# A change to a kernel

A Trainium2 kernel in Tile for eight cores. Each change is traced through the code before it is run; then its result is given, and at the end why.

## The inputs

From the reference program:

~~~python
kernel_name = 'mk_adaln_d1_jaxref_r4_cea15e'
~~~

The reference program's inputs, by name, type and shape, before any split over the cores:

~~~text
L0_attn_x: bfloat16 [4, 1024, 256]
L0_attn_wq: bfloat16 [256, 256]
L0_attn_wk: bfloat16 [256, 256]
L0_attn_wv: bfloat16 [256, 256]
L0_attn_wo: bfloat16 [256, 256]
L0_ffn_router_w: bfloat16 [256, 8]
L0_ffn_router_b: bfloat16 [8]
L0_ffn_w1: bfloat16 [8, 256, 1024]
L0_ffn_b1: bfloat16 [8, 1024]
L0_ffn_w2: bfloat16 [8, 1024, 256]
L0_ffn_b2: bfloat16 [8, 256]
L0_c: bfloat16 [4, 256]
L0_wmod: bfloat16 [256, 1536]
~~~

## The kernel

This version passes the check below. Parts that the changes do not touch are left out, as marked.

~~~python
import contextlib
from concourse import bass, mybir
from concourse.libnrt import PhysicalAddress
from concourse.replica_groups import logical_to_physical_core_id
from concourse.kernels.custom_comms.operand import get_peer_info
BF = mybir.dt.bfloat16
F32 = mybir.dt.float32
ALU = mybir.AluOpType
ACT = mybir.ActivationFunctionType
AX = mybir.AxisListType
PSUM = bass.MemoryType.PSUM
ENGS = [mybir.EngineType.PE, mybir.EngineType.Activation, mybir.EngineType.DVE, mybir.EngineType.Pool,
        mybir.EngineType.SP]
POOL = [mybir.EngineType.Pool]
GROUP = [list(range(8))]
BIG = 128.0
NT = 8
NO = 4
NH = 8
E = 8
KSEL = 512
ROUNDS = 5
CAP = 96
NRES = 4
def input_shard_spec():
    return {
        "L0_attn_x": (("core_a", "core_b"), None, None),
        "L0_c": (("core_a", "core_b"), None),
        "L0_attn_wq": ("hbm", None),
        "L0_attn_wk": ("hbm", None),
        "L0_attn_wv": ("hbm", None),
    }
def _peer(arm, r):
    phys = logical_to_physical_core_id(arm.logical - arm.logical % 8 + r, arm.node_id_4)
    return PhysicalAddress.from_phys(phys, node_id=arm.node_id_4)
def _ndma(info):
    return bin(info.peer_dma_mask).count("1")
def kernel(tc, ins, outs):
# ... lines 39 to 44 left out
    with contextlib.ExitStack() as st:
        cst = st.enter_context(tc.tile_pool(name="cst", bufs=1))
        wk_ = st.enter_context(tc.tile_pool(name="wk", bufs=2))
        ast = st.enter_context(contextlib.ExitStack())
        atp = ast.enter_context(tc.tile_pool(name="atp", bufs=1))
        wa_ = ast.enter_context(tc.tile_pool(name="wa", bufs=3))
        ep = ast.enter_context(tc.tile_pool(name="ep", bufs=4))
        psA = ast.enter_context(tc.tile_pool(name="psA", bufs=2, space=PSUM))
        def pst():
            return psA.tile([128, 512], F32, name="pt_", tag="t")
        def pstb():
            return psA.tile([128, 1024], BF, name="ptb_", tag="t")
        def psS():
            return psA.tile([128, 2, 512], F32, name="pS", tag="S")
        x_sb = atp.tile([128, NT, 256], BF, name="x_sb", tag="Tx_sb")
        xv = x[0].rearrange("(t p) d -> p t d", p=128)
        wmod = atp.tile([128, 2, 1536], BF, name="wmod")
        cT = atp.tile([128, 2], BF, name="cT")
        wqkv = atp.tile([128, 3, 256], BF, name="wqkv")
        wo = atp.tile([128, 2, 256], BF, name="wo")
        rw = cst.tile([128, 2, 8], BF, name="rw")
        rb = cst.tile([128, 8], BF, name="rb")
        b1n = atp.tile([64, 128], BF, name="b1n")
        b2n = cst.tile([16, 256], BF, name="b2n")
        b2g = cst.tile([16, 2, 256], BF, name="b2g")
        x_own = atp.tile([128, NO, 256], BF, name="x_own")
        wmv = ins["L0_wmod"][:, :].rearrange("(k p) n -> p k n", p=128)
        a.dma_start(out=cT[:], in_=ins["L0_c"][0].rearrange("(k p) -> p k", p=128))
        sy.dma_start(out=wmod[:, :, 0:512], in_=wmv[:, :, 0:512])
        a.dma_start(out=x_sb[:, 0:4, :], in_=xv[:, 0:4, :])
        for i, n in enumerate(("L0_attn_wq", "L0_attn_wk", "L0_attn_wv")):
# ... lines 76 to 90 left out
        w1 = [cst.tile([128, 2, 1024], BF, name=f"w1{e}") for e in range(NRES)]
        w2 = [cst.tile([128, 8, 256], BF, name=f"w2{e}") for e in range(NRES)]
        for e in range(NRES):
            sy.dma_start(out=w1[e][:], in_=ins["L0_ffn_w1"][e].rearrange("(k p) f -> p k f", p=128))
            sy.dma_start(out=w2[e][:], in_=ins["L0_ffn_w2"][e].rearrange("(t p) h -> p t h", p=128))
        def asel(ap, pattern, op, fill, base, cm):
            g.affine_select(out=ap, in_=ap, pattern=pattern, compare_op=op, fill=fill, base=base, channel_multiplier=cm)
        ident = cst.tile([128, 128], BF, name="ident")
        g.memset(ident[:], 0.0)
        asel(ident[:], [[-1, 128]], ALU.not_equal, 1.0, 0, 1)
        eps = cst.tile([128, NT], F32, name="eps")
        v.memset(eps[:], -0.5)
        parc = cst.tile([128, 1], F32, name="parc")
        v.tensor_copy(parc[:], eps[:, bass.ds(par_v, 1)])
        nbig = cst.tile([128, 1], F32, name="nbig")
        v.memset(nbig[:], -BIG)
        zrow = atp.tile([1, 272], BF, name="zrow")
        v.memset(zrow[:], 0.0)
        ones = cst.tile([128, 512], BF, name="ones")
        v.memset(ones[:], 1.0)
        tri = atp.tile([128, 128], BF, name="tri")
        hm = atp.tile([128, NH], BF, name="hm")
        hm2 = atp.tile([128, 4], BF, name="hm2")
        kg = atp.tile([128, 2, 128], BF, name="kg")
        rk = atp.tile([128, 2, 128], BF, name="rk")
        a0g = atp.tile([128, 2, 128], BF, name="a0g")
        hmf = atp.tile([128, NH], F32, name="hmf")
        selM = atp.tile([128, 4, 128], BF, name="selM")
        krow = atp.tile([128, 1], F32, name="krow")
        stri = cst.tile([128, 128], BF, name="stri")
        penF = atp.tile([128, 128], BF, name="penF")
        penD = atp.tile([128, 128], BF, name="penD")
        penN = atp.tile([128, 128], BF, name="penN")
        iota1 = cst.tile([128, 128], BF, name="iota1")
        zsq = atp.tile([128, 128], BF, name="zsq")
        rank = cst.tile([1, 1], mybir.dt.int32, name="rank")
        zidx = atp.tile([128, 128], F32, name="zidx")
        iota16 = cst.tile([128, 16], F32, name="iota16")
        vx = atp.tile([128, NT, NH, 17], BF, name="vx")
        sels = {n: atp.tile([128, 4, 128], BF, name=f"sel{n}") for n in "VKQN"}
# ... lines 131 to 162 left out
        big = cst.tile([128, NO, 8, 256], BF, name="big")
        KT = atp.tile([128, 4, 1024], BF, name="KT", tag="TKT")
        QT = atp.tile([128, 4, 1024], BF, name="QT")
# ... lines 166 to 168 left out
        stt = atp.tile([128, NT, 6], F32, name="stt")
        mv = atp.tile([128, NT, 2], F32, name="mv")
        rstd = atp.tile([128, NT], F32, name="rstd")
        xT = atp.tile([128, 2, 1024], BF, name="xT", tag="TxT")
        def turn(hf):
            pt = psA.tile([128, 2, 1024], BF, name="pT", tag="S")
            for k in range(2):
                for t in range(4):
                    pe.transpose(pt[:, k, t * 128:(t + 1) * 128], x_sb[:, hf * 4 + t, k * 128:(k + 1) * 128], ident[:])
                if k and hf == 0:
                    v.tensor_copy(xT[:, k, 0:512], pt[:, k, 0:512])
                else:
                    a.activation(xT[:, k, hf * 512:(hf + 1) * 512], pt[:, k, 0:512], ACT.Copy)
        def stats(hf):
            tl = range(hf * 4, hf * 4 + 4)
            sl = slice(hf * 4, hf * 4 + 4)
            for t in tl:
                v.bn_stats(stt[:, t, :], x_sb[:, t, :])
                v.bn_aggr(mv[:, t, :], stt[:, t, :])
            v.tensor_scalar(rstd[:, sl], mv[:, sl, 1], 1e-5, None, op0=ALU.add)
            g.tensor_tensor(rstd[:, sl], rstd[:, sl], eps[:, sl], op=ALU.pow)
        modT = atp.tile([128, 10], F32, name="modT")
        sc1 = atp.tile([128, 2], F32, name="sc1")
        scb = atp.tile([128, 2], BF, name="scb")
# ... lines 193 to 196 left out
        def mod_cols(lo, hi):
            p = pst()
            for m in range(lo, hi):
                for k in range(2):
                    pe.matmul(p[:, m:m + 1], wmod[:, k, m * 128:(m + 1) * 128], scb[:, k:k + 1],
                              start=(k == 0), stop=(k == 1))
            v.tensor_copy(modT[:, lo:hi], p[:, lo:hi])
# ... lines 204 to 206 left out
        wT = atp.tile([128, 2, 384], BF, name="wT")
        wf = atp.tile([128, 2, 384], F32, name="wf", tag="Twf")
        wh = atp.tile([128, 2, 2, 384], BF, name="wh", tag="Twh")
        c2b = atp.tile([128, 384], F32, name="c2b")
        mh = atp.tile([128, 4], BF, name="mh")
        ml = atp.tile([128, 4], BF, name="ml")
        for i in range(3):
# ... lines 214 to 216 left out
            a.activation(wT[:, :, i * 128:(i + 1) * 128], pw[:, 0:256].rearrange("p (k n) -> p k n", k=2),
                         ACT.Copy, scale=0.25 if i == 0 else 1.0)
        def mod_rows(w, scale):
            c = slice(2 * w, 2 * w + 2)
            v.tensor_scalar(mh[:, c], modT[:, c], scale, None, op0=ALU.mult)
            v.scalar_tensor_tensor(ml[:, c], modT[:, c], scale, mh[:, c], op0=ALU.mult, op1=ALU.subtract)
            p = pst()
            for k in range(2):
                for hl in range(2):
                    pe.matmul(p[:, 0:384], (mh, ml)[hl][:, 2 * w + k:2 * w + k + 1].broadcast_to([128, 128]), wT[:, k, :],
                              start=(k + hl == 0), stop=(k + hl == 2))
            return p
# ... lines 229 to 236 left out
        sp = atp.tile([128, NT, 256], BF, name="sp")
        sgk = atp.tile([128, NT, 128], BF, name="sgk")
        mkp = atp.tile([128, NT, 24, 16], BF, name="mkp")
        kT = atp.tile([128, 1024], BF, name="kT")
        qT = atp.tile([128, 1024], BF, name="qT")
        skT = atp.tile([128, 1024], BF, name="skT")
        sqT = atp.tile([128, 1024], BF, name="sqT")
        oq = atp.tile([128, 1024], BF, name="oq")
        pmx = atp.tile([128, 1024], BF, name="pmx")
        pmn = atp.tile([128, 1024], BF, name="pmn")
        qm = atp.tile([128, 1024], BF, name="qm", tag="Tqm")
        ZQ = atp.tile([128, 2, 1024], BF, name="ZQ")
        tot0 = atp.tile([128, 2, 1], F32, name="tot0")
        ends_ = atp.tile([128, 2, 2, 4], F32, name="ends")
        over_ = atp.tile([128, 2, 4], BF, name="over")
        flg = atp.tile([1, 65], mybir.dt.int32, name="flg")
        wz = atp.tile([128, NT, NH], F32, name="wz")
        a0m = atp.tile([128, NH, 128], BF, name="a0m", tag="Ta0m")
        kTm = atp.tile([128, NH, 128], BF, name="kTm", tag="TkTm")
        def project(t):
# ... lines 257 to 261 left out
            mx = wa_.tile([128, 24], F32, name="mx")
            aj = wa_.tile([128, 24, 16], F32, name="aj")
            cj = wa_.tile([128, 24, 16], F32, name="cj")
# ... lines 265 to 273 left out
        def features(hf):
# ... lines 275 to 285 left out
            q1 = wa_.tile([128, 512], BF, name="q1", bufs=1)
            q2 = wa_.tile([128, 512], BF, name="q2", bufs=1)
# ... lines 288 to 291 left out
        def keys(hf, b2):
            s_ = slice(hf * 512, hf * 512 + 512)
            p2 = psS() if hf == 0 else None
            for b in (2 * b2, 2 * b2 + 1):
                p = p2[:, b % 2, :] if hf == 0 else pst()[:]
                pe.matmul(p, sels["V"][:, b, :], kT[:, s_], start=True, stop=False)
                pe.matmul(p, sels["K"][:, b, :], skT[:, s_], start=False, stop=True)
                if hf == 1:
                    a.activation(KT[:, b, s_], p, ACT.Identity, bias=krow[:, 0:1])
            if hf == 0:
                a.activation(KT[:, 2 * b2:2 * b2 + 2, s_], p2[:], ACT.Identity, bias=krow[:, 0:1])
        def queries(hf, b2):
            s_ = slice(hf * 512, hf * 512 + 512)
            p2 = psS() if hf == 0 else None
            for b in (2 * b2, 2 * b2 + 1):
                p = p2[:, b % 2, :] if hf == 0 else pst()[:]
                pe.matmul(p, sels["V"][:, b, :], qT[:, s_], start=True, stop=False)
                pe.matmul(p, sels["Q"][:, b, :], sqT[:, s_], start=False, stop=False)
                pe.matmul(p, selM[:, b, :], qm[:, s_], start=False, stop=True)
                if b % 2:
                    v.tensor_copy(QT[:, b, s_], p)
                else:
                    a.activation(QT[:, b, s_], p, ACT.Copy)
        def counts(hf):
# ... lines 316 to 319 left out
            for w in range(2):
                cn = pst()
                for t in range(4):
                    T = hf * 4 + t
# ... lines 324 to 327 left out
                t1 = wa_.tile([128, 512], BF, name=f"t{w}", bufs=1)
                fac = (oq, sqT)[w][:, s_]
                if hf == 0:
                    v.tensor_copy(tot0[:, w, :], cn[:, 511:512])
                    v.tensor_tensor(t1[:], cn[:], fac, op=ALU.mult)
                    if w == 0:
                        a0 = wa_.tile([128, 128], F32, name="a0")
# ... lines 335 to 348 left out
            if hf == 0:
                ok = wa_.tile([128, 128], BF, name="ok")
# ... lines 351 to 379 left out
        def zero_weights(hf):
            p = pst()
            for t in range(4):
                T = hf * 4 + t
                pe.matmul(p[:, t * 8:t * 8 + 8], qm[:, T * 128:(T + 1) * 128], hm[:], start=True, stop=True)
            a.activation(wz[:, hf * 4:hf * 4 + 4, :].rearrange("p t h -> p (t h)"), p[:, 0:32], ACT.Exp, scale=-1.0)
# ... lines 386 to 389 left out
        def pv_fence(hf, T2, first):
            if first:
                pvs[hf, T2] = psA.tile([128, 2, NH, 17], F32, name="pv", tag="v")
            pe.matmul(pvs[hf, T2][:].rearrange("p t h d -> p (t h d)"), zrow[:, 0:128], zrow[:, 0:272], start=first, stop=not first)
        def pv_warm(hf):
            pe.matmul(pvs[hf, 0][:].rearrange("p t h d -> p (t h d)"), zsq[:], kT[:, 0:272], start=False, stop=False)
        def pv_add(hf, T, h, lhs, rhs):
            pe.matmul(pvs[hf, T % 4 // 2][:, T % 2, h, :], lhs, rhs, start=False, stop=False)
        def scores(unit, b):
# ... lines 399 to 409 left out
            et = ep.tile([128, 2, 512], BF, name="et")
            a.activation(et[:, :, 0:n], pS[:, :, 0:n], ACT.Exp, bias=nbig[:, 0:1])
            return et
        def values(hf, unit, b, et):
            for s in range(2):
                c = 0
                for (kb, q0, w) in unit:
                    for i in range(w // 128):
                        pv_add(hf, q0 // 128 + i, 2 * b + s, et[:, s, c + i * 128:c + i * 128 + 128], vx[:, kb, 2 * b + s, :])
                    c += w
        pvc = atp.tile([128, NT, NH, 17], F32, name="pvc")
        def collect(hf):
            for T2 in range(2):
                T_ = slice(hf * 4 + T2 * 2, hf * 4 + T2 * 2 + 2)
                pv_fence(hf, T2, False)
                if hf == 0:
                    v.tensor_copy(pvc[:, T_], pvs[hf, T2][:])
                else:
                    v.tensor_tensor(pvc[:, T_], pvs[hf, T2][:], tzs[:, T_], op=ALU.add)
        def negatives():
            f1 = atp.tile([128, NH, 128], BF, name="f1", tag="Twf")
            mn = atp.tile([128, NH, 128], BF, name="mn", tag="Twh")
            qn = atp.tile([128, 4, 128], BF, name="qn")
            en = atp.tile([128, NH, 128], BF, name="en", tag="Tx_sb")
# ... lines 434 to 471 left out
        att = atp.tile([128, 2, NO, 128], BF, name="att")
        tzs = atp.tile([128, NT, NH, 17], F32, name="tzs", tag="TxT")
        own = atp.tile([128, NO, 128], BF, name="own")
        rcv = atp.tile([128, NO, 128], BF, name="rcv")
        def zeros(Ts):
            zs = {}
            def add(T):
                p = pst()
                for h in range(NH):
                    pe.matmul(p[:, h * 17:h * 17 + 17], zs[T, h // 4][:, h % 4, :], vx[:, 0, h, :], start=True, stop=True)
                v.tensor_tensor(tzs[:, T], p[:, 0:136].rearrange("p (h d) -> p h d", h=NH),
                                wz[:, T, :].unsqueeze(2).broadcast_to([128, NH, 17]), op=ALU.mult)
            for T in Ts:
                c_ = slice(T * 128, T * 128 + 128)
                for gr in range(2):
# ... lines 487 to 490 left out
                    z = wa_.tile([128, 4, 128], BF, name="zs", bufs=4)
# ... lines 492 to 503 left out
        def finish(hf):
            for T2 in range(2):
                s2 = slice(hf * 4 + T2 * 2, hf * 4 + T2 * 2 + 2)
                rec = wa_.tile([128, 2, NH], F32, name="rec")
                v.reciprocal(rec[:], pvc[:, s2, :, 16])
                v.tensor_tensor(att[:, :, hf * 2 + T2, :].rearrange("p t (h d) -> p t h d", d=16), pvc[:, s2, :, 0:16],
                                rec[:].unsqueeze(3).broadcast_to([128, 2, NH, 16]), op=ALU.mult)
        def slow():
            some = nc.values_load(flg[0:1, 64:65], engines=ENGS, min_val=0, max_val=64 * 128)
            sc = atp.tile([128, 2, 1024], F32, name="sc", tag="TKT")
            so, sw = sc[:, 0, :], sc[:, 1, :]
            rel = atp.tile([128, 1024], mybir.dt.int16, name="rel", tag="Ta0m")
            pr = atp.tile([128, 1024], BF, name="pr", tag="TkTm")
            prT = atp.tile([128, 1024], BF, name="prT", tag="Tqm")
            t128 = atp.tile([128, NT], F32, name="t128")
            m8 = atp.tile([128, 8], F32, name="m8")
            nm = atp.tile([128, 1], F32, name="nm")
            qh = atp.tile([128, 128], BF, name="qh")
# ... lines 522 to 526 left out
            with tc.If(some > 0, preferred_fallthrough_block=False):
                with tc.For_i(0, NT, 1) as T:
                    with tc.For_i(0, NH, 1) as h:
                        f = nc.values_load(flg[0:1, bass.ds(T * NH + h, 1)], engines=ENGS, min_val=0, max_val=128)
                        with tc.If(f > 0):
                            v.tensor_scalar(qh[:], qT[:, bass.ds(T * 128, 128)], hmf[:, bass.ds(h, 1)], None, op0=ALU.mult)
                            v.tensor_scalar(so, rel[:], t128[:, bass.ds(T, 1)], -1e30, op0=ALU.is_gt, op1=ALU.mult)
                            for c0 in (0, 512):
                                p = pst()
                                pe.matmul(p[:], qh[:], kT[:, c0:c0 + 512], start=True, stop=True)
                                v.tensor_tensor(so[:, c0:c0 + 512], so[:, c0:c0 + 512], p[:], op=ALU.add)
                            for r in range(8):
                                src = so if r == 0 else sw
                                v.max(out=m8[:], in_=src)
                                v.match_replace(out=sw, in_to_replace=m8[:], in_values=src, imm_value=-3e38)
                                if r == 0:
                                    v.tensor_scalar(nm[:], m8[:, 0:1], -1.0, None, op0=ALU.mult)
                            a.activation(pr[:], so, ACT.Exp, bias=nm[:, 0:1])
                            v.scalar_tensor_tensor(pr[:], sw, -2e38, pr[:], op0=ALU.is_lt, op1=ALU.mult)
                            p = pstb()
                            for kb in range(NT):
                                pe.transpose(p[:, kb * 128:kb * 128 + 128], pr[:, kb * 128:kb * 128 + 128], ident[:])
                            v.tensor_copy(prT[:], p[:])
                            p = pst()
                            for kb in range(NT):
                                pe.matmul(p[:, 0:17], prT[:, kb * 128:kb * 128 + 128], vx[:, kb, bass.ds(h, 1), :].squeeze(1),
# ... lines 553 to 555 left out
        def drain(gen):
            for _ in gen:
                pass
        gbb = cst.tile([128, 256], F32, name="gbb")
        cbb = cst.tile([128, 2, 256], BF, name="cbb")
        b1T = cst.tile([128, 64], F32, name="b1T")
        woT = atp.tile([128, 2, 256], BF, name="woT")
        gsg = atp.tile([128, 4], F32, name="gsg")
        wog = atp.tile([128, 2, 256], BF, name="wog")
        t8 = atp.tile([128, 2, 2, 8], F32, name="t8")
        t8b = atp.tile([128, 2, 2, 2, 8], BF, name="t8b")
        wr = atp.tile([128, 2, 2, 8], BF, name="wr")
        wrf = atp.tile([128, 2, 8], F32, name="wrf")
        rmean = atp.tile([128, 8], F32, name="rmean")
        c2r = atp.tile([128, 8], F32, name="c2r")
        def later_rows():
            v.tensor_scalar(zsq[:], KT[:, 0, 0:128], 0.0, None, op0=ALU.mult)
            mod_cols(4, 10)
            v.scalar_tensor_tensor(rank[:], zsq[0:1, 0:1], 0.0, iota1[0:1, bass.ds(pid_v, 1)], op0=ALU.mult, op1=ALU.add)
            yield
            v.tensor_scalar(modT[:, 8:10], modT[:, 8:10], 1.0, None, op0=ALU.add)
            for j, c in ((0, 8), (1, 6)):
                for k in range(2):
                    v.tensor_scalar(t8[:, j, k, :], rw[:, k, :], modT[:, c + k:c + k + 1], None, op0=ALU.mult)
            v.tensor_copy(t8b[:, 0], t8[:])
            v.tensor_tensor(t8b[:, 1], t8[:], t8b[:, 0], op=ALU.subtract)
            yield
            p = pst()
            for j in range(2):
                for k in range(2):
# ... lines 586 to 588 left out
            v.tensor_tensor(c2r[:], p[:, 8:16], rb[:], op=ALU.add)
            v.tensor_tensor(wrf[:], t8[:, 0], rmean[:].unsqueeze(1).broadcast_to([128, 2, 8]), op=ALU.subtract)
            v.tensor_copy(wr[:, 0], wrf[:])
            v.tensor_tensor(wr[:, 1], wrf[:], wr[:, 0], op=ALU.subtract)
            yield
            v.tensor_scalar(gsg[:, 0:2], modT[:, 4:6], 0.0, 2.0, op0=ALU.is_ge, op1=ALU.mult)
            v.scalar_tensor_tensor(gsg[:, 2:4], modT[:, 4:6], -1.0, modT[:, 4:6], op0=ALU.mult, op1=ALU.max)
            v.tensor_scalar(gsg[:, 2:4], gsg[:, 2:4], 0.25, None, op0=ALU.max)
            v.scalar_tensor_tensor(modT[:, 4:6], gsg[:, 0:2], -1.0, gsg[:, 2:4], op0=ALU.add, op1=ALU.mult)
            p = pstb()
            pe.transpose(p[:, 0:64], b1n[:], ident[0:64, 0:64])
            v.tensor_copy(b1T[:], p[:, 0:64])
            for t in range(2):
                v.tensor_scalar(wog[:, t, :], wo[:, t, :], modT[:, 4 + t:5 + t], None, op0=ALU.mult)
            yield
            p = pstb()
            for ks in range(2):
                for t in range(2):
                    pe.transpose(p[:, (ks * 2 + t) * 128:(ks * 2 + t + 1) * 128], wog[:, t, ks * 128:(ks + 1) * 128], ident[:])
            v.tensor_copy(woT[:].rearrange("p s n -> p (s n)"), p[:, 0:512])
            yield
        def turns(*gens):
            gens = list(gens)
            while gens:
                for gn in list(gens):
                    try:
                        next(gn)
                        yield
                    except StopIteration:
                        gens.remove(gn)
        done = []
        def of_zeros():
            yield from zeros(range(4))
            while 0 not in done:
                yield
            v.tensor_tensor(pvc[:, 0:4], pvc[:, 0:4], tzs[:, 0:4], op=ALU.add)
            finish(0)
            while 1 not in done:
                yield
            yield from zeros(range(4, NT))
        def of_keys(neg):
            yield from neg
            done.append(0)
            yield from overflows(0)
        def of_counts(rows):
            yield from counts(1)
            zero_weights(1)
            done.append(1)
            yield
            for o in range(NO):
                g.tensor_copy(big[:, o], qm[:, 1023:1024].unsqueeze(2).broadcast_to([128, 8, 256]))
            yield from rows
            yield from overflows(1)
# ... lines 642 to 700 left out
        x1 = cst.tile([128, NO, 256], F32, name="x1")
        h2 = cst.tile([128, NO, 256], BF, name="h2")
        scs = cst.tile([128, NO, E], F32, name="scs")
        st2 = atp.tile([128, NO, 6], F32, name="st2")
        mv2 = atp.tile([128, NO, 2], F32, name="mv2")
        rs2 = atp.tile([128, NO], F32, name="rs2")
        lg = atp.tile([128, NO, E], F32, name="lg")
        red = atp.tile([128, NO], F32, name="red")
        a2i = atp.tile([128, E, NO], F32, name="a2i")
        a2o = cst.tile([128, 8, NO], F32, name="a2o")
        with tc.collective(replica_groups=GROUP, shared_outs=[rcv[:]], sems=1, stream="x") as cc:
            for arm in tc.SwitchCoreId(POOL):
# ... lines 713 to 717 left out
                cc.wait_inc(cc.sems[0], _ndma(info), acquire=[rcv[:]])
        v.tensor_copy(own[:], att[:, bass.ds(par_v, 1)].squeeze(1))
        aT = atp.tile([128, 2, NO, 128], BF, name="aT")
        for ks, src in enumerate((own, rcv)):
            p = pstb()
            for o in range(NO):
                pe.transpose(p[:, o * 128:o * 128 + 128], src[:, o, :], ident[:])
            if ks == 0:
                a.activation(aT[:, ks].rearrange("p n i -> p (n i)"), p[:, 0:512], ACT.Copy)
            else:
                a.activation(aT[:, ks, 0:2].rearrange("p n i -> p (n i)"), p[:, 0:256], ACT.Copy)
                v.tensor_copy(aT[:, ks, 2:4].rearrange("p n i -> p (n i)"), p[:, 256:512])
        x1bs = []
        pws = []
        for hf in range(2):
            p = psS()[:, 0, :]
            for n in range(2):
                pe.matmul(p[:, n * 256:(n + 1) * 256], aT[:, 0, hf * 2 + n, :], woT[:, 0, :], start=True, stop=False)
                pe.matmul(p[:, n * 256:(n + 1) * 256], aT[:, 1, hf * 2 + n, :], woT[:, 1, :], start=False, stop=True)
            pws.append(p)
        for hf in range(2):
            o2 = slice(hf * 2, hf * 2 + 2)
            v.tensor_tensor(x1[:, o2, :], pws[hf].rearrange("p (n c) -> p n c", n=2), x_own[:, o2, :], op=ALU.add)
            x1b = wa_.tile([128, 2, 256], BF, name="x1b", bufs=2)
            a.activation(x1b[:], x1[:, o2, :], ACT.Copy)
            x1bs.append(x1b)
        for o in range(NO):
            v.bn_stats(st2[:, o, :], x1[:, o, :])
        for o in range(NO):
            v.bn_aggr(mv2[:, o, :], st2[:, o, :])
        v.tensor_scalar(rs2[:], mv2[:, :, 1], 1e-5, None, op0=ALU.add)
        g.tensor_tensor(rs2[:], rs2[:], eps[:, 0:NO], op=ALU.pow)
        pr_ = pst()
        for hf in range(2):
            p = psA.tile([128, 2, 1024], BF, name="pT", tag="S")[:, 0, :]
            for n in range(2):
                for k in range(2):
                    pe.transpose(p[:, (k * 2 + n) * 128:(k * 2 + n + 1) * 128], x1bs[hf][:, n, k * 128:(k + 1) * 128], ident[:])
            hT = wa_.tile([128, 2, 256], BF, name="hT", bufs=2)
            a.activation(hT[:].rearrange("p k n -> p (k n)"), p[:, 0:512], ACT.Copy)
            for n in range(2):
                o = hf * 2 + n
                for k in range(2):
                    for hl in range(2):
                        pe.matmul(pr_[:, o * 8:o * 8 + 8], hT[:, k, n * 128:(n + 1) * 128], wr[:, hl, k, :], start=(k + hl == 0), stop=(k + hl == 2))
        bc = lambda t: t.unsqueeze(2).broadcast_to([128, NO, E])
        v.tensor_tensor(lg[:], pr_[:, 0:32].rearrange("p (o e) -> p o e", o=NO), bc(rs2[:]), op=ALU.mult)
        v.tensor_tensor(lg[:], lg[:], c2r[:].unsqueeze(1).broadcast_to([128, NO, E]), op=ALU.add)
        v.tensor_reduce(red[:], lg[:], axis=AX.X, op=ALU.max)
        v.tensor_tensor(lg[:], lg[:], bc(red[:]), op=ALU.subtract)
        a.activation(lg[:], lg[:], ACT.Exp)
        v.tensor_reduce(red[:], lg[:], axis=AX.X, op=ALU.add)
        v.reciprocal(red[:], red[:])
        v.tensor_tensor(a2i[:].rearrange("p e o -> p o e"), lg[:], bc(red[:]), op=ALU.mult)
        v.tensor_copy(scs[:], a2i[:].rearrange("p e o -> p o e"))
        with tc.collective(replica_groups=GROUP, shared_outs=[a2o[:]], sems=1, stream="a2a") as cc:
            inc = cc.remote_dma_broadcast_einops(a2o[:], a2i[:], remote_sem=cc.sems[0], rearrange="R p S f -> S p R f")
            cc.wait_inc(cc.sems[0], inc, acquire=[a2o[:]])
        lo_ = cst.tile([128, 1], F32, name="lo_")
        v.tensor_scalar(lo_[:], rs2[:, 0:1], 0.0, None, op0=ALU.mult)
        sv = a2o[:].rearrange("p r f -> p (r f)")
        w = 1.0
        for r in range(ROUNDS):
            w /= 16.0
            th = wk_.tile([128, 16], F32, name="th")
            cm = wk_.tile([128, 16, 32], BF, name="cm")
            ct = wk_.tile([128, 16], BF, name="ct")
            nn = wk_.tile([128, 1], F32, name="nn")
            v.tensor_scalar(th[:], iota16[:], w, lo_[:, 0:1], op0=ALU.mult, op1=ALU.add)
            v.tensor_tensor(cm[:], sv.unsqueeze(1).broadcast_to([128, 16, 32]),
                            th[:].unsqueeze(2).broadcast_to([128, 16, 32]), op=ALU.is_ge)
            with nc.allow_low_precision("counts up to 32 are exact in bf16"):
                v.tensor_reduce(ct[:], cm[:], axis=AX.X, op=ALU.add)
            p = pst()
            pe.matmul(p[:, 0:16], ones[:, 0:128], ct[:], start=True, stop=True)
            v.tensor_scalar(th[:], p[:, 0:16], KSEL - 0.5, 0.0, op0=ALU.is_ge, op1=ALU.add, accum_out=nn[:])
            v.scalar_tensor_tensor(lo_[:], nn[:], w, lo_[:], op0=ALU.mult, op1=ALU.add)
        scl = atp.tile([128, 2], BF, name="scl")
        rsl = atp.tile([128, NO], F32, name="rsl")
        v.scalar_tensor_tensor(scl[:], a2o[:, 0, 0:2], 0.0, scb[:], op0=ALU.mult, op1=ALU.add)
        v.scalar_tensor_tensor(rsl[:], a2o[:, 0, :], 0.0, rs2[:], op0=ALU.mult, op1=ALU.add)
        for part in (3, 4, 5):
            p = psS()[:, 0, :]
            for k in range(2):
                pe.matmul(p[:, 0:256], scl[:, k:k + 1].broadcast_to([128, 128]), wmod[:, k, part * 256:(part + 1) * 256], start=(k == 0), stop=(k == 1))
            if part == 3:
                v.tensor_copy(cbb[:, 0, :], p[:, 0:256])
            elif part == 4:
                v.tensor_scalar(cbb[:, 1, :], p[:, 0:256], 1.0, None, op0=ALU.add)
            else:
                gb1 = wa_.tile([128, 256], F32, name="gb1", bufs=1)
                v.tensor_scalar(gb1[:], p[:, 0:256], 0.0, 2.0, op0=ALU.is_ge, op1=ALU.mult)
                v.tensor_scalar(gbb[:], p[:, 0:256], -1.0, None, op0=ALU.mult)
                v.tensor_tensor(gbb[:], gbb[:], p[:, 0:256], op=ALU.max)
                v.tensor_scalar(gbb[:], gbb[:], 0.25, None, op0=ALU.max)
                v.scalar_tensor_tensor(gbb[:], gb1[:], -1.0, gbb[:], op0=ALU.add, op1=ALU.mult)
        for hf in range(2):
            o2 = slice(hf * 2, hf * 2 + 2)
            xh = wa_.tile([128, 2, 256], BF, name="xh", bufs=1)
            for n in range(2):
                o = hf * 2 + n
                v.tensor_scalar(xh[:, n, :], x1[:, o, :], mv2[:, o, 0:1], rsl[:, o:o + 1], op0=ALU.subtract, op1=ALU.mult)
            g.tensor_tensor(xh[:], xh[:], cbb[:, 1, :].unsqueeze(1).broadcast_to([128, 2, 256]), op=ALU.mult)
            g.tensor_tensor(h2[:, o2, :], xh[:], cbb[:, 0, :].unsqueeze(1).broadcast_to([128, 2, 256]), op=ALU.add)
        ast.close()
        late = st.enter_context(tc.tile_pool(name="late", bufs=1, reuse_waits="tile"))
        for e in range(NRES, E):
            w1.append(late.tile([128, 2, 1024], BF, name=f"w1{e}"))
            w2.append(late.tile([128, 8, 256], BF, name=f"w2{e}"))
            sy.dma_start(out=w1[e][:], in_=ins["L0_ffn_w1"][e].rearrange("(k p) f -> p k f", p=128))
            sy.dma_start(out=w2[e][:], in_=ins["L0_ffn_w2"][e].rearrange("(t p) h -> p t h", p=128))
        msel = late.tile([128, 8, NO], F32, name="msel")
        msk = late.tile([128, E, NO], F32, name="msk")
        slot = late.tile([128, NO, E], F32, name="slot")
        gmb = late.tile([128, NO, E], BF, name="gmb")
        gT = late.tile([16, 2, 128], BF, name="gT")
        with tc.tile_pool(name="ps1", bufs=4, space=PSUM, reuse_waits="tile") as ps:
            hi_ = late.tile([128, 1], F32, name="hi_")
            abv = late.tile([128, 32], BF, name="abv")
            abn = late.tile([128, 1], F32, name="abn")
            abb = late.tile([128, 1], BF, name="abb")
            eq = late.tile([128, 32], BF, name="eq")
            eqs = late.tile([128, 32], BF, name="eqs")
            cum = late.tile([128, 33], BF, name="cum")
            need = late.tile([128, 1], F32, name="need")
            v.tensor_scalar(hi_[:], lo_[:], w, None, op0=ALU.add)
            v.tensor_scalar(abv[:], sv, hi_[:, 0:1], 0.0, op0=ALU.is_ge, op1=ALU.add, accum_out=abn[:])
            v.tensor_scalar(eq[:], sv, lo_[:, 0:1], None, op0=ALU.is_ge)
            v.tensor_copy(abb[:], abn[:])
            wps = ps.tile([128, 512], F32, name="wps", tag="w", bufs=1)
            def warm_on(t, n):
                for _ in range(n):
                    pe.matmul(wps[:, 0:256], ones[:, 0:128], t.unsqueeze(1).broadcast_to([128, 8, 32]), start=True, stop=True)
            warm_on(eq[:], 2)
            perm = lambda t: t.rearrange("p (b s o) -> p b o s", b=4, s=2)
            nat = lambda t: t.rearrange("p (b o s) -> p b o s", b=4, s=2)
            v.tensor_tensor(nat(eqs[:]), perm(eq[:]), perm(abv[:]), op=ALU.subtract)
            v.memset(cum[:, 0:1], 0.0)
            v.tensor_tensor_scan(cum[:, 1:33], eqs[:], eqs[:], 0.0, op0=ALU.add, op1=ALU.bypass)
            p = ps.tile([128, 512], F32, name="pc", tag="t")
# ... lines 858 to 864 left out
            with tc.collective(replica_groups=GROUP, shared_outs=[msk[:]], sems=1, stream="msk") as cc:
                inc = cc.remote_dma_broadcast_einops(msk[:], msel[:], remote_sem=cc.sems[0], rearrange="R p S f -> S p R f")
                cc.wait_inc(cc.sems[0], inc, acquire=[msk[:]])
            b2m = late.tile([16, 2], F32, name="b2m")
            v.tensor_reduce(b2m[:], ident[0:16, 0:16].rearrange("p (t e) -> p t e", t=2), axis=AX.X, op=ALU.add)
            for t2 in range(2):
                v.scalar_tensor_tensor(b2g[:, t2, :], b2n[:], b2m[:, t2:t2 + 1], gbb[0:16, :], op0=ALU.mult, op1=ALU.mult)
            mskb = late.tile([128, NO, E], BF, name="mskb")
            car = late.tile([128, NO, E], BF, name="car")
            v.tensor_copy(mskb[:], msk[:].rearrange("p e o -> p o e"))
# ... lines 875 to 878 left out
            p = ps.tile([128, 512], F32, name="pc", tag="t")
# ... lines 880 to 884 left out
            p = ps.tile([128, 1024], BF, name="pg", tag="t")
            for t2 in range(2):
                pe.transpose(p[0:16, t2 * 128:(t2 + 1) * 128], gmb[:, t2 * 2:t2 * 2 + 2, :].rearrange("p o e -> p (o e)"), ident[:])
            a.activation(gT[:].rearrange("p o i -> p (o i)"), p[0:16, 0:256], ACT.Copy)
            warm_on(car[:].rearrange("p o e -> p (o e)"), 4)
        oh = late.tile([128, NO, E, CAP], BF, name="oh")
        ohg = late.tile([128, NO, E * CAP], BF, name="ohg")
        ohT = late.tile([128, E * CAP // 128, NO, 128], BF, name="ohT")
        iota2 = late.tile([128, CAP], BF, name="iota2")
        g.tensor_copy(iota2[:, 0:CAP - 64], iota1[:, 64:CAP])
        g.tensor_copy(iota2[:, CAP - 64:CAP], iota1[:, 0:64])
        hs = late.tile([128, 2, E, CAP], BF, name="hs")
        eo = late.tile([128, E * CAP // 128, 256], BF, name="eo")
        res = late.tile([128, NO, 256], BF, name="res")
        with (tc.tile_pool(name="psY", bufs=1, space=PSUM, reuse_waits="tile") as psY,
              tc.tile_pool(name="psF", bufs=6, space=PSUM, reuse_waits="tile") as psF,
              tc.tile_pool(name="fp", bufs=3) as fp):
            py = psY.tile([128, 2, 2, 256], F32, name="py")
            def gather(e0, n):
                en = slice(e0, e0 + n)
                for o in range(NO):
                    for e in range(e0, e0 + n):
                        v.tensor_scalar(oh[:, o, e, :], iota1[:, 0:CAP], slot[:, o, e:e + 1], None, op0=ALU.is_equal)
                for k in range(2):
                    p = psF.tile([128, 512], F32, name="ph", tag="t")
                    for o in range(NO):
                        pe.matmul(p[:, 0:n * CAP], h2[:, o, k * 128:(k + 1) * 128],
                                  oh[:, o, en, :].rearrange("p e s -> p (e s)"), start=(o == 0), stop=(o == NO - 1))
                    if n == 4 or k == 0:
                        a.activation(hs[:, k, en, :].rearrange("p e s -> p (e s)"), p[:, 0:n * CAP], ACT.Copy)
                    else:
                        v.tensor_copy(hs[:, k, en, :].rearrange("p e s -> p (e s)"), p[:, 0:n * CAP])
            def gated(e):
                for o in range(NO):
                    g.tensor_scalar(ohg[:, o, e * CAP:(e + 1) * CAP], (iota1, iota2)[e % 2][:, 0:CAP], slot[:, o, e:e + 1],
                                    scs[:, o, e:e + 1], op0=ALU.is_equal, op1=ALU.mult)
            def turned(j):
                p = psF.tile([128, 1024], BF, name="pot", tag="t")
                for o in range(NO):
                    pe.transpose(p[:, o * 128:(o + 1) * 128], ohg[:, o, j * 128:(j + 1) * 128], ident[:])
                a.activation(ohT[:, j].rearrange("p o i -> p (o i)"), p[:, 0:512], ACT.Copy)
            def scatter(j):
                for o in range(NO):
                    pe.matmul(py[:, o // 2, o % 2], ohT[:, j, o, :], eo[:, j, :], start=False,
                              stop=(j == E * CAP // 128 - 1 and o % 2 == 1))
            def expert(e):
                h1 = fp.tile([128, 8, CAP], BF, name="h1")
                for f4 in range(2):
                    p = psF.tile([128, 512], F32, name="pf", tag="t")
                    for fi in range(4):
                        ft = f4 * 4 + fi
                        for k in range(2):
                            pe.matmul(p[:, fi * CAP:(fi + 1) * CAP], w1[e][:, k, ft * 128:(ft + 1) * 128], hs[:, k, e, :],
                                      start=(k == 0), stop=(k == 1))
                    for fi in range(4):
                        ft = f4 * 4 + fi
                        if fi % 2 == 0:
                            a.activation(h1[:, ft, :], p[:, fi * CAP:(fi + 1) * CAP], ACT.Relu,
                                         bias=b1T[:, e * 8 + ft:e * 8 + ft + 1])
                        else:
                            v.tensor_scalar(h1[:, ft, :], p[:, fi * CAP:(fi + 1) * CAP],
                                            b1T[:, e * 8 + ft:e * 8 + ft + 1], 0.0, op0=ALU.add, op1=ALU.max)
                gated(e)
                if e % 4:
                    turned(e // 4 * 3 + e % 4 - 1)
                p = psF.tile([128, 512], F32, name="pe2", tag="t")
                for ft in range(8):
                    pe.matmul(p[0:CAP, 0:256], h1[:, ft, :], w2[e][:, ft, :], start=(ft == 0), stop=(ft == 7))
                at = e * CAP
                for lo, hi in (((0, CAP),) if e % 4 == 0 else ((0, 64), (64, CAP))):
                    d = at + (lo if e % 2 == 0 else (lo + CAP - 64 if lo == 0 else 0))
                    v.tensor_tensor(eo[d % 128:d % 128 + hi - lo, d // 128, :], p[lo:hi, 0:256], gbb[lo:hi, :], op=ALU.mult)
                if e == 0:
                    for t2 in range(2):
                        pe.matmul(py[:, t2].rearrange("p o c -> p (o c)"), gT[:, t2, :], b2g[:].rearrange("p o c -> p (o c)"),
                                  start=True, stop=False)
                for j in late_[e]:
# ... lines 962 to 966 left out
            ovt = late.tile([128, 32], BF, name="ovt")
            ovs = late.tile([128, 1], F32, name="ovs")
            ovb = late.tile([128, 1], BF, name="ovb")
            flx = late.tile([1, 1], mybir.dt.int32, name="flx")
            v.tensor_scalar(ovt[:], oh[:, 3, 3, 0:1].broadcast_to([128, 32]), 0.0, None, op0=ALU.mult)
            v.tensor_tensor(ovt[:], ovt[:], slot[:].rearrange("p o e -> p (o e)"), op=ALU.add)
            v.tensor_scalar(ovt[:], ovt[:], CAP + 0.5, 0.0, op0=ALU.is_gt, op1=ALU.add, accum_out=ovs[:])
            v.tensor_copy(ovb[:], ovs[:])
            p = psF.tile([128, 512], F32, name="pgs", tag="t")
# ... lines 976 to 982 left out
            slx = late.tile([128, NO, E], F32, name="slx")
            y1x = late.tile([128, 256], F32, name="y1x")
            bf_ = big[:].rearrange("p o r c -> p (o r c)")
            cut = lambda lo, a_, b_: bf_[:, lo:lo + a_ * b_].rearrange("p (a b) -> p a b", a=a_)
            w1x, w2x, ohx, hsx = cut(0, 2, 1024), cut(2048, 8, 256), cut(4096, NO, CAP), cut(4608, 2, CAP)
            h1x, eox, ohTx = cut(5120, 8, CAP), bf_[:, 6144:6400], cut(6400, NO, 128)
            v.tensor_copy(slx[:], slot[:])
# ... lines 990 to 992 left out
            with tc.If(extra > 0, preferred_fallthrough_block=False):
                with tc.For_i(1, -(-512 // CAP), 1) as _:
                    v.tensor_scalar(slx[:], slx[:], -float(CAP), None, op0=ALU.add)
                    with tc.For_i(0, E, 1) as ex:
# ... lines 997 to 1000 left out
                        for k in range(2):
                            p = psF.tile([128, 512], F32, name="ph", tag="t")
                            for o in range(NO):
                                pe.matmul(p[:, 0:CAP], h2[:, o, k * 128:(k + 1) * 128], ohx[:, o], start=(o == 0), stop=(o == NO - 1))
                            a.activation(hsx[:, k], p[:, 0:CAP], ACT.Copy)
                        for ft in range(8):
                            p = psF.tile([128, 512], F32, name="pf", tag="t")
                            for k in range(2):
                                pe.matmul(p[:, 0:CAP], w1x[:, k, ft * 128:(ft + 1) * 128], hsx[:, k], start=(k == 0), stop=(k == 1))
                            a.activation(h1x[:, ft], p[:, 0:CAP], ACT.Relu, bias=b1T[:, bass.ds(ex * 8 + ft, 1)])
                        p = psF.tile([128, 512], F32, name="pe2", tag="t")
                        for ft in range(8):
                            pe.matmul(p[0:CAP, 0:256], h1x[:, ft], w2x[:, ft], start=(ft == 0), stop=(ft == 7))
                        a.activation(eox[0:CAP], p[0:CAP, 0:256], ACT.Copy)
                        p = psF.tile([128, 1024], BF, name="pot", tag="t")
                        for o in range(NO):
                            pe.transpose(p[0:CAP, o * 128:(o + 1) * 128], ohx[:, o], ident[:])
                        v.tensor_copy(ohTx[0:CAP].rearrange("p o i -> p (o i)"), p[0:CAP, 0:512])
                        for o in range(NO):
                            p = psF.tile([128, 512], F32, name="pyx", tag="t")
                            pe.matmul(p[:, 0:256], ohTx[0:CAP, o], eox[0:CAP], start=True, stop=True)
                            v.tensor_tensor(y1x[:], p[:, 0:256], gbb[:], op=ALU.mult)
                            v.scalar_tensor_tensor(x1[:, o, :], y1x[:], scs[:, o, bass.ds(ex, 1)], x1[:, o, :], op0=ALU.mult, op1=ALU.add)
            for o in range(NO):
                v.tensor_tensor(res[:, o, :], py[:, o // 2, o % 2], x1[:, o, :], op=ALU.add)
        ov = out[:, :, :].rearrange("b (o s p) d -> o p b s d", s=2, p=128)
        for o in range(NO):
            with tc.collective(replica_groups=GROUP, shared_outs=[big[:, o]], sems=1, stream=f"out{o}") as cc:
                for arm in tc.SwitchCoreId(POOL):
                    me = arm.logical % 8
                    if me == 0:
                        cc.wait_entry_barrier(synchronizes=[big[:, o]])
                        tot_ = sum(_ndma(get_peer_info(_peer(arm, r), arm.pa)) for r in range(1, 8))
                        cc.wait_inc(cc.sems[0], tot_, acquire=[big[:, o]])
                    else:
                        dst = _peer(arm, 0)
                        info = get_peer_info(arm.pa, dst)
# ... lines 1038 to 1047 left out
~~~

## The check

Each version is built for the chip and then run in the instruction-level simulator with its race detector on. The run must end, and the outputs must be finite and agree with the reference within bounds. A version can fail by a data race, a semaphore race, a deadlock, NaN or inf, wrong values, a read of memory that it has not written, or a refusal by the build. The simulator fills memory that was never written with NaN and refuses most reads of bytes that still belong to an earlier tile. Tile gives a tile its slot at its first write; tiles of one tag take their slots in the order in which the code first writes them, while other ready work may be reordered; a deadlock over slots is found when the kernel is built. The race detector takes semaphore waits and drains, with what follows from them, as order. Queue order serves between TensorE's matmuls and transposes, except in the row-tile case below; on another engine it does not order a compute instruction's write after an earlier compute instruction's read, whatever the distance. It also counts as data races, when nothing orders them, two engines on one PSUM bank and 32-partition quadrant, reads included; two matmuls from different row tiles of one tiling mode into one bank and quadrant; and two Pool instructions in which different Q7 cores both read or both write the same 16 partitions, the cores being counted from each operand's start partition. A wait on an engine's compute instruction covers its earlier compute instructions. Most reads of SBUF or PSUM bytes last written under another tensor's name are refused, padding included.

## Change 1, to the kernel above

~~~diff
--- before.py
+++ after.py
@@ -20,6 +20,7 @@
 E = 8
 KSEL = 512
 ROUNDS = 5
+TDVE = 12
 CAP = 96
 NRES = 4
 def input_shard_spec():
@@ -557,7 +558,8 @@
             for _ in gen:
                 pass
         gbb = cst.tile([128, 256], F32, name="gbb")
-        cbb = cst.tile([128, 2, 256], BF, name="cbb")
+        ln2 = cst.tile([128, 4], F32, name="ln2")
+        b2m = cst.tile([16, 2], F32, name="b2m")
         b1T = cst.tile([128, 64], F32, name="b1T")
         woT = atp.tile([128, 2, 256], BF, name="woT")
         gsg = atp.tile([128, 4], F32, name="gsg")
@@ -574,6 +576,7 @@
             v.scalar_tensor_tensor(rank[:], zsq[0:1, 0:1], 0.0, iota1[0:1, bass.ds(pid_v, 1)], op0=ALU.mult, op1=ALU.add)
             yield
             v.tensor_scalar(modT[:, 8:10], modT[:, 8:10], 1.0, None, op0=ALU.add)
+            v.tensor_copy(ln2[:], modT[:, 6:10])
             for j, c in ((0, 8), (1, 6)):
                 for k in range(2):
                     v.tensor_scalar(t8[:, j, k, :], rw[:, k, :], modT[:, c + k:c + k + 1], None, op0=ALU.mult)
@@ -727,6 +730,20 @@
             else:
                 a.activation(aT[:, ks, 0:2].rearrange("p n i -> p (n i)"), p[:, 0:256], ACT.Copy)
                 v.tensor_copy(aT[:, ks, 2:4].rearrange("p n i -> p (n i)"), p[:, 256:512])
+        scl = atp.tile([128, 2], BF, name="scl")
+        gb1 = wa_.tile([128, 256], F32, name="gb1", bufs=1)
+        v.scalar_tensor_tensor(scl[:], own[:, 0, 0:2], 0.0, scb[:], op0=ALU.mult, op1=ALU.add)
+        p = pst()
+        for k in range(2):
+            pe.matmul(p[:, 0:256], scl[:, k:k + 1].broadcast_to([128, 128]), wmod[:, k, 1280:1536], start=(k == 0), stop=(k == 1))
+        v.tensor_scalar(gb1[:], p[:, 0:256], 0.0, 2.0, op0=ALU.is_ge, op1=ALU.mult)
+        v.tensor_scalar(gbb[:], p[:, 0:256], -1.0, None, op0=ALU.mult)
+        v.tensor_tensor(gbb[:], gbb[:], p[:, 0:256], op=ALU.max)
+        v.tensor_scalar(gbb[:], gbb[:], 0.25, None, op0=ALU.max)
+        v.scalar_tensor_tensor(gbb[:], gb1[:], -1.0, gbb[:], op0=ALU.add, op1=ALU.mult)
+        v.tensor_reduce(b2m[:], ident[0:16, 0:16].rearrange("p (t e) -> p t e", t=2), axis=AX.X, op=ALU.add)
+        for t2 in range(2):
+            g.scalar_tensor_tensor(b2g[:, t2, :], b2n[:], b2m[:, t2:t2 + 1], gbb[0:16, :], op0=ALU.mult, op1=ALU.mult)
         x1bs = []
         pws = []
         for hf in range(2):
@@ -784,41 +801,23 @@
             ct = wk_.tile([128, 16], BF, name="ct")
             nn = wk_.tile([128, 1], F32, name="nn")
             v.tensor_scalar(th[:], iota16[:], w, lo_[:, 0:1], op0=ALU.mult, op1=ALU.add)
-            v.tensor_tensor(cm[:], sv.unsqueeze(1).broadcast_to([128, 16, 32]),
-                            th[:].unsqueeze(2).broadcast_to([128, 16, 32]), op=ALU.is_ge)
             with nc.allow_low_precision("counts up to 32 are exact in bf16"):
-                v.tensor_reduce(ct[:], cm[:], axis=AX.X, op=ALU.add)
+                for en, t0, t1 in ((g, TDVE, 16), (v, 0, TDVE)):
+                    if t0 == t1:
+                        continue
+                    en.tensor_tensor(cm[:, t0:t1], sv.unsqueeze(1).broadcast_to([128, t1 - t0, 32]),
+                                     th[:, t0:t1].unsqueeze(2).broadcast_to([128, t1 - t0, 32]), op=ALU.is_ge)
+                    en.tensor_reduce(ct[:, t0:t1], cm[:, t0:t1], axis=AX.X, op=ALU.add)
             p = pst()
             pe.matmul(p[:, 0:16], ones[:, 0:128], ct[:], start=True, stop=True)
             v.tensor_scalar(th[:], p[:, 0:16], KSEL - 0.5, 0.0, op0=ALU.is_ge, op1=ALU.add, accum_out=nn[:])
             v.scalar_tensor_tensor(lo_[:], nn[:], w, lo_[:], op0=ALU.mult, op1=ALU.add)
-        scl = atp.tile([128, 2], BF, name="scl")
         rsl = atp.tile([128, NO], F32, name="rsl")
-        v.scalar_tensor_tensor(scl[:], a2o[:, 0, 0:2], 0.0, scb[:], op0=ALU.mult, op1=ALU.add)
+        nmr = atp.tile([128, NO], F32, name="nmr")
         v.scalar_tensor_tensor(rsl[:], a2o[:, 0, :], 0.0, rs2[:], op0=ALU.mult, op1=ALU.add)
-        for part in (3, 4, 5):
-            p = psS()[:, 0, :]
-            for k in range(2):
-                pe.matmul(p[:, 0:256], scl[:, k:k + 1].broadcast_to([128, 128]), wmod[:, k, part * 256:(part + 1) * 256], start=(k == 0), stop=(k == 1))
-            if part == 3:
-                v.tensor_copy(cbb[:, 0, :], p[:, 0:256])
-            elif part == 4:
-                v.tensor_scalar(cbb[:, 1, :], p[:, 0:256], 1.0, None, op0=ALU.add)
-            else:
-                gb1 = wa_.tile([128, 256], F32, name="gb1", bufs=1)
-                v.tensor_scalar(gb1[:], p[:, 0:256], 0.0, 2.0, op0=ALU.is_ge, op1=ALU.mult)
-                v.tensor_scalar(gbb[:], p[:, 0:256], -1.0, None, op0=ALU.mult)
-                v.tensor_tensor(gbb[:], gbb[:], p[:, 0:256], op=ALU.max)
-                v.tensor_scalar(gbb[:], gbb[:], 0.25, None, op0=ALU.max)
-                v.scalar_tensor_tensor(gbb[:], gb1[:], -1.0, gbb[:], op0=ALU.add, op1=ALU.mult)
-        for hf in range(2):
-            o2 = slice(hf * 2, hf * 2 + 2)
-            xh = wa_.tile([128, 2, 256], BF, name="xh", bufs=1)
-            for n in range(2):
-                o = hf * 2 + n
-                v.tensor_scalar(xh[:, n, :], x1[:, o, :], mv2[:, o, 0:1], rsl[:, o:o + 1], op0=ALU.subtract, op1=ALU.mult)
-            g.tensor_tensor(xh[:], xh[:], cbb[:, 1, :].unsqueeze(1).broadcast_to([128, 2, 256]), op=ALU.mult)
-            g.tensor_tensor(h2[:, o2, :], xh[:], cbb[:, 0, :].unsqueeze(1).broadcast_to([128, 2, 256]), op=ALU.add)
+        v.scalar_tensor_tensor(nmr[:], mv2[:, :, 0], -1.0, rsl[:], op0=ALU.mult, op1=ALU.mult)
+        for o in range(NO):
+            a.activation(h2[:, o, :], x1[:, o, :], ACT.Identity, bias=nmr[:, o:o + 1], scale=rsl[:, o:o + 1])
         ast.close()
         late = st.enter_context(tc.tile_pool(name="late", bufs=1, reuse_waits="tile"))
         for e in range(NRES, E):
@@ -865,10 +864,6 @@
             with tc.collective(replica_groups=GROUP, shared_outs=[msk[:]], sems=1, stream="msk") as cc:
                 inc = cc.remote_dma_broadcast_einops(msk[:], msel[:], remote_sem=cc.sems[0], rearrange="R p S f -> S p R f")
                 cc.wait_inc(cc.sems[0], inc, acquire=[msk[:]])
-            b2m = late.tile([16, 2], F32, name="b2m")
-            v.tensor_reduce(b2m[:], ident[0:16, 0:16].rearrange("p (t e) -> p t e", t=2), axis=AX.X, op=ALU.add)
-            for t2 in range(2):
-                v.scalar_tensor_tensor(b2g[:, t2, :], b2n[:], b2m[:, t2:t2 + 1], gbb[0:16, :], op0=ALU.mult, op1=ALU.mult)
             mskb = late.tile([128, NO, E], BF, name="mskb")
             car = late.tile([128, NO, E], BF, name="car")
             v.tensor_copy(mskb[:], msk[:].rearrange("p e o -> p o e"))
@@ -911,9 +906,11 @@
                         pe.matmul(p[:, 0:n * CAP], h2[:, o, k * 128:(k + 1) * 128],
                                   oh[:, o, en, :].rearrange("p e s -> p (e s)"), start=(o == 0), stop=(o == NO - 1))
                     if n == 4 or k == 0:
-                        a.activation(hs[:, k, en, :].rearrange("p e s -> p (e s)"), p[:, 0:n * CAP], ACT.Copy)
+                        a.activation(hs[:, k, en, :].rearrange("p e s -> p (e s)"), p[:, 0:n * CAP], ACT.Identity,
+                                     bias=ln2[:, k:k + 1], scale=ln2[:, 2 + k:3 + k])
                     else:
-                        v.tensor_copy(hs[:, k, en, :].rearrange("p e s -> p (e s)"), p[:, 0:n * CAP])
+                        v.tensor_scalar(hs[:, k, en, :].rearrange("p e s -> p (e s)"), p[:, 0:n * CAP],
+                                        ln2[:, 2 + k:3 + k], ln2[:, k:k + 1], op0=ALU.mult, op1=ALU.add)
             def gated(e):
                 for o in range(NO):
                     g.tensor_scalar(ohg[:, o, e * CAP:(e + 1) * CAP], (iota1, iota2)[e % 2][:, 0:CAP], slot[:, o, e:e + 1],
@@ -1002,7 +999,7 @@
                             p = psF.tile([128, 512], F32, name="ph", tag="t")
                             for o in range(NO):
                                 pe.matmul(p[:, 0:CAP], h2[:, o, k * 128:(k + 1) * 128], ohx[:, o], start=(o == 0), stop=(o == NO - 1))
-                            a.activation(hsx[:, k], p[:, 0:CAP], ACT.Copy)
+                            a.activation(hsx[:, k], p[:, 0:CAP], ACT.Identity, bias=ln2[:, k:k + 1], scale=ln2[:, 2 + k:3 + k])
                         for ft in range(8):
                             p = psF.tile([128, 512], F32, name="pf", tag="t")
                             for k in range(2):
~~~

### Trace

1. The hunks, in order.
 - Constant `TDVE = 12`.
 - `cst` loses `cbb` (1024 bytes per partition) and gains `ln2` [128,4] F32 and `b2m` [16,2] F32.
 - `later_rows` gains `v.tensor_copy(ln2[:], modT[:, 6:10])`.
 - After the `aT` loop: `scl`, `gb1`, a `pst()` tile (tag "t"), the `gbb` chain, `b2m`, and `b2g` written by Pool.
 - Selection rounds: compare and reduce are split, columns 12:16 on Pool and 0:12 on VectorE.
 - The rows for parts 3 to 5 and the `xh`/`h2` Pool chain go. `nmr` and four ScalarE writes of `h2` come in.
 - The late `b2m`/`b2g` block goes.
 - `gather` and the overflow loop apply `ln2` while leaving PSUM.

2. Does `ln2` hold what `cbb` held? `mod_cols` writes `modT[:, m]` from `wmod[:, k, m * 128:(m + 1) * 128]`, so column m, partition p is modulation output m*128+p. Part 3 is outputs 768 to 1023, columns 6 and 7; part 4 is columns 8 and 9. The copy comes after `modT[:, 8:10]` gets its 1.0, so `ln2[:, 0:2]` is the shift and `ln2[:, 2:4]` is one plus the scale. The later in-place writes touch only `modT[:, 4:6]`. Values agree, now in fp32 where `cbb` was bf16.

3. Is the per-partition axis right where `ln2` is used? In `gather`, `lhsT` is `h2[:, o, k * 128:(k + 1) * 128]`, so PSUM partition p is feature k*128+p. Scale `ln2[:, 2 + k]` and bias `ln2[:, k]` match for k=0 and k=1. In the old code the affine preceded the gather; a one-hot column with a single 1 commutes with it.

4. What of an empty slot? Its gathered column was 0 and is now the shift. Expert output for that slot is finite but different. `ohg` is built from `is_equal` against `slot`, so no token has a 1 there, and `scatter` multiplies by zero rows of `ohT`. The overflow path does the same through `ohTx`. Its `hsx` line is also altered, so both paths agree.

5. `h2`: `activation(..., Identity, bias=nmr, scale=rsl)` gives x1*r - mean*r. `nmr` is `mv2[:, :, 0]` [128,4] times -1 times `rsl`, the same shape. The Trainium skill's ScalarE page gives func(scale*in+bias), with scale and bias as immediates or per-partition pointers; both here are F32 [128,1] in SBUF. In `gather` the input is PSUM, which ScalarE reads. The VectorE branch has one PSUM tensor and two F32 pointers, meeting the shared-dtype rule.

6. The early gate. `scl` is `own[:, 0, 0:2]*0 + scb`. `own` is written in full by `v.tensor_copy(own[:], ...)` before it; `att` comes from the reciprocal path, finite in a passing kernel. `wmod[:, k, 1280:1536]` is part 5 (5*256=1280). The two matmuls fill 256 fp32 columns of one bank with `start` on k=0. `gbb` then goes through the same five operations, and nothing printed writes `gbb` later. Only its time moves.

7. Can the extra "t" tile lock the two slots? First writes in code order: pstb for `own`, pstb for `rcv`, the gate tile, then `pr_`. The gate tile takes the slot freed by the `own` evacuation; its input `scl` depends on `own` and `scb`, not on `rcv`. Its last reader is `v.tensor_tensor(gbb..., op=ALU.max)`. `pr_` needs the slot freed by the `rcv` copies and is held until `lg`. Rounds come after that. Tag "S" has three fewer tiles. No cycle forms. `gb1` has tag bufs=1 and only one instance in the printed lines.

8. `b2m`: `ident[0:16, 0:16]` viewed (t e) sums to 1 where p//8 equals t; F32 output, all 16 partitions written. `b2n` is its operand as before; its DMA is among lines left out, but the old code read the same tile. `b2g` on Pool: `b2n`, `b2m`, `gbb[0:16]`, all SBUF from partition 0, so no PSUM operand reaches Pool. The old block sat between `msk` and `mskb`; its removal takes no wait needed elsewhere, since Tile derives PE's wait on `b2g` from the new writer.

9. Rounds, by hand. Trip one is Pool: `cm[:, 12:16]` from `sv` [128,4,32] against `th[:, 12:16]`, then `ct[:, 12:16]`. VectorE does `cm[:, 0:12]` and `ct[:, 0:12]`. Together they cover 16 columns, so `pe.matmul(... ct[:])` reads no unwritten byte; bytes 0 to 23 and 24 to 31 of `ct` are disjoint. Trips 3 (the middle one) and 5 repeat with fresh slots of 2.
 Is Pool's read of `th` closed before VectorE rewrites `th[:]`? That write takes `p`, whose matmul takes `ct[:]`, whose columns 12:16 come from Pool's reduce after its compare. Tile also tracks the overlap.

10. Pool compare followed by Pool reduce: could a core read another core's bytes? The GPSIMD page of the Trainium skill warns that consecutive Pool instructions are no barrier between cores. All operands start at partition 0, so core k reads what core k wrote; Tile records the read-after-write besides. Counts reach at most 32, exact in bf16, and both reduces lie inside `allow_low_precision`.

11. Is a free-axis `tensor_reduce` legal on Pool, and `scalar_tensor_tensor` there? The GPSIMD page recommends VectorE for free-axis reduction and measures a Pool reduce along partitions; it does not state that the free-axis form is refused. For `scalar_tensor_tensor` on Pool the Trainium skill does not say. Operands break no stated memory or start rule. This stays a residual build risk rather than a fault shown by code.

12. Names and lifetimes. `en`, `t0`, `t1` at kernel level: `gather` assigns its own `en`, and no printed later closure reads the others free. `rsl`, `nmr`, `mv2` live in `atp`; `ast.close()` follows the `h2` writes, and `late` reuses with `reuse_waits="tile"`. `h2`, `x1`, `ln2`, `b2g` are in `cst` and survive. SBUF shrinks by roughly 1 KiB in `cst`, plus `xh`.

13. Weighing. No printed line gives a race, an unwritten read or a wrong value. The riskiest new access is Pool's share of `ct`, closed by the disjoint columns and the matmul on all of `ct[:]`; the remaining doubt is the builder's acceptance of the new Pool instructions. The forecast is a pass.

Verdict before the run: it passes the check (chance of passing: 77 in 100).

### Result

The version was refused by the build.

~~~text
ValueError: I-2857: Engine Pool is invalid for TensorScalarPtr instruction. Must be DVE. A scalar_tensor_tensor runs only on the Vector engine (DVE), and the compiler refuses the program. Use nc.vector.scalar_tensor_tensor
~~~

## Trying a fix

Step 11 left this open as a residual build risk: the message settles it. Engine Pool is invalid for TensorScalarPtr, and the only `g.scalar_tensor_tensor` printed is the `b2g[:, t2, :]` write. That line must go to the named engine, DVE; its operands, all in SBUF from partition 0, can stay.

~~~diff
--- before.py
+++ after.py
@@ -744,5 +744,5 @@
         v.tensor_reduce(b2m[:], ident[0:16, 0:16].rearrange("p (t e) -> p t e", t=2), axis=AX.X, op=ALU.add)
         for t2 in range(2):
-            g.scalar_tensor_tensor(b2g[:, t2, :], b2n[:], b2m[:, t2:t2 + 1], gbb[0:16, :], op0=ALU.mult, op1=ALU.mult)
+            v.scalar_tensor_tensor(b2g[:, t2, :], b2n[:], b2m[:, t2:t2 + 1], gbb[0:16, :], op0=ALU.mult, op1=ALU.mult)
         x1bs = []
         pws = []
~~~

The same operation on `b2g` stood on VectorE before the change, so the build accepts its form, and Tile derives the waits anew. No tile or byte is added. The remaining risk is that the refusal hid a second one: the rounds still put `tensor_reduce` over the free axis and a broadcast `is_ge` compare on Pool. That outweighs any doubt about values or races. Chance of passing: 66 in 100.

The patched version was refused by the build.

~~~text
   AssertionError: tensor_tensor on nc.gpsimd: is_ge with in0 dt.float32, in1 dt.float32 and out dt.bfloat16 has no Pool-engine datapath: with a floating-point out the Pool engine runs only pow, or add, subtract and mult on floating-point inputs (neuron-cc: NCC_IBIR766 "the Pool engine only supports pow/add/subtract/mult for float TensorTensor", or NCC_IXCG966 / NCC_IXCG083 when in0 is a 32- or 64-bit integer); use nc.vector.tensor_tensor
~~~

### A second try, on top of the first

The first fault is gone: the build no longer refuses `scalar_tensor_tensor`. One that it hid now shows. `is_ge` with in0 and in1 float32 and out bfloat16 is the compare in the rounds: `sv` and `th` are F32, `cm` is BF. With `TDVE = 12` the loop's first trip is `(g, 12, 16)`, so Pool gets `en.tensor_tensor(cm[:, 12:16], ...)`. For a floating-point out a Pool `tensor_tensor` runs only pow, add, subtract and mult. The change set this off by splitting the compare. A repair can give all 16 columns to VectorE. `TDVE = 16` does so through the change's own `if t0 == t1: continue`, and also takes the untested free-axis `tensor_reduce` off Pool; moving the compare alone would leave that reduce there. The other printed `g.tensor_tensor` calls use pow, so none repeats the slip.

~~~diff
--- before.py
+++ after.py
@@ -21,5 +21,5 @@
 KSEL = 512
 ROUNDS = 5
-TDVE = 12
+TDVE = 16
 CAP = 96
 NRES = 4
~~~

The Pool trip becomes 16 to 16 and is skipped; the VectorE trip covers 0 to 16, the same compare and reduce as before the change, so `ct` is written in full. The early gate, `ln2`, `nmr` and the ScalarE writes of `h2` stay. Those have not yet run, so a slot, race or value fault there could still show, but steps 2 to 8 give no sign of one. Chance of passing: 87 in 100.

The patched version passed the check.

The run confirms the patched version for the check; it was not run on a chip. The patch cures both refusals. It gives up both moves of work from VectorE to Pool: the `b2g` product is VectorE's again, though it stays at its new place, and at `TDVE = 16` all 16 columns of the rounds are VectorE's, with the `g` trip of the loop left as dead code. Whether Pool would accept the free-axis `tensor_reduce` remains untested, since neither message names it. The printed lines show no other place to mend.

## Why change 1 failed

Two rules decide the case, and both come from the build's messages. A `scalar_tensor_tensor` is accepted on VectorE alone, whatever the memory, dtype or start partition of its operands. A Pool `tensor_tensor` with a floating-point out is limited to four arithmetic operations, and a comparison is not among them.

Before the change the `b2g` product, the compare and the reduce of the rounds were all issued by `v`. Pool's printed `tensor_tensor` work was pow, mult and add, which the second rule allows.

On a chip. The build refuses this version, so no program exists and nothing reaches a chip.

The trace in hindsight. Step 11 asked the right question about `scalar_tensor_tensor` on Pool and left it as "a residual build risk"; step 13 then forecast a pass, so an open question was counted almost as permission. The printed code held a hint: every other printed `scalar_tensor_tensor` is issued by `v`, the removed `b2g` line among them. The hint does not prove the rule, which the message states. Step 8 checked only the operands of the Pool form, which leaves the legality of the operation open.

The second fault was never asked about. Steps 9 and 10 traced Pool's compare for coverage, ordering and exact counts, and step 11 listed `tensor_reduce` and `scalar_tensor_tensor` but not `is_ge`. The kernel before the change shows pow, mult and add in Pool's `tensor_tensor`; its printed Pool comparisons are the `is_equal` of a `tensor_scalar` in `gated` and the `not_equal` of an `affine_select`, which are other instructions.

Step 11 also treated Pool's `tensor_reduce` as a doubt. No result decides it, and the patched version no longer issues it. The first refusal hid the second, which showed only once the first was repaired.

To carry over. When a change moves an instruction from `v` to `g`, check that Pool accepts that instruction with that ALU operation and those dtypes, as well as its operands. `scalar_tensor_tensor` is refused on Pool, and so is a `tensor_tensor` with a floating-point out whose operation is not pow, add, subtract or mult, as `is_ge` is not; a form that no printed line issues there deserves real weight in the forecast.
